# A change to a kernel

A Trainium2 kernel in Tile for eight cores. Each change is traced through the code before it is run; then its result is given, and at the end why.

## The inputs

From the reference program:

~~~python
kernel_name = 'mk_seq_preln_d2_jaxref_r4_9c5523'
~~~

The reference program's inputs, by name, type and shape, before any split over the cores:

~~~text
L0_attn_x: bfloat16 [16, 512, 256]
L0_attn_Wq: bfloat16 [256, 256]
L0_attn_bq: bfloat16 [256]
L0_attn_Wk: bfloat16 [256, 256]
L0_attn_bk: bfloat16 [256]
L0_attn_Wv: bfloat16 [256, 256]
L0_attn_bv: bfloat16 [256]
L0_attn_Wo: bfloat16 [256, 256]
L0_attn_bo: bfloat16 [256]
L0_ffn_W_r: bfloat16 [256, 256]
L0_ffn_W_k: bfloat16 [256, 256]
L0_ffn_W_v: bfloat16 [256, 256]
L0_ffn_mu_r: bfloat16 [256]
L0_ffn_mu_k: bfloat16 [256]
L1_attn_q_w: bfloat16 [256, 256]
L1_attn_k_w: bfloat16 [256, 256]
L1_attn_v_w: bfloat16 [256, 256]
L1_attn_o_w: bfloat16 [256, 256]
L1_ffn_wf: bfloat16 [256, 256]
L1_ffn_uf: bfloat16 [256, 256]
L1_ffn_bf: bfloat16 [256]
L1_ffn_wi: bfloat16 [256, 256]
L1_ffn_ui: bfloat16 [256, 256]
L1_ffn_bi: bfloat16 [256]
L1_ffn_wc: bfloat16 [256, 256]
L1_ffn_uc: bfloat16 [256, 256]
L1_ffn_bc: bfloat16 [256]
L1_ffn_wo: bfloat16 [256, 256]
L1_ffn_uo: bfloat16 [256, 256]
L1_ffn_bo: bfloat16 [256]
L1_ffn_in_c: bfloat16 [256]
~~~

## The kernel

This version passes the check below. Parts that the changes do not touch are left out, as marked.

~~~python
import ml_dtypes
import numpy as np
import concourse.bass as bass
from concourse import mybir
from concourse.libnrt import ArmIdentity
from concourse.replica_groups import get_dma_mask_from_physical
BF = mybir.dt.bfloat16
F32 = mybir.dt.float32
ACT = mybir.ActivationFunctionType
OP = mybir.AluOpType
EPS = 1e-5
GROUPS = [list(range(8))]
EXP_SHIFT = -40.0
REC_LO = 1e-30
REC_HI = 1e25
WARM = 26
def input_shard_spec():
    return {}
def _constants():
    bf = ml_dtypes.bfloat16
    ident = np.eye(128, dtype=np.float32)
    p = np.arange(128)[:, None]
# ... lines 23 to 48 left out
def kernel(tc, ins, outs):
    nc = tc.nc
    out = outs[0]
    V, S, G, T, SY = nc.vector, nc.scalar, nc.gpsimd, nc.tensor, nc.sync
    from contextlib import ExitStack
    with ExitStack() as outer:
        cp = outer.enter_context(tc.sbuf_pool(name="const", bufs=1))
        es = outer.enter_context(ExitStack())
        x2pool = es.enter_context(tc.sbuf_pool(name="x2pool", bufs=1))
        recs = cp.tile([128, 16, 16], F32, name="recs")
        flags = cp.tile([128, 8], F32, name="flags")
        V.memset(flags[:], 256.0)
        done = [0]
        wp = es.enter_context(tc.sbuf_pool(name="work", bufs=2))
        pp = es.enter_context(tc.sbuf_pool(name="pt", bufs=5))
        kmp = es.enter_context(tc.sbuf_pool(name="km", bufs=3))
        early = ExitStack()
        psS = es.enter_context(tc.psum_pool(name="psS", bufs=2))
        psV = es.enter_context(tc.psum_pool(name="psV", bufs=2))
        psM = es.enter_context(tc.psum_pool(name="psM", bufs=2))
        ep = early.enter_context(tc.sbuf_pool(name="early", bufs=1))
        def mm(o, l, r, start, stop):
            T.matmul(o, lhsT=l, rhs=r, start=start, stop=stop, skip_group_check=True)
        def in_order(insts):
            for a, b in zip(insts, insts[1:]):
                tc.add_manual_dep(b.ins, a.ins.name, mybir.DependencyInfo(mybir.DependencyClass.NoSync, mybir.DependencyReason.DATA))
# ... lines 75 to 77 left out
        pid = SY.partition_id()
        xin = {}
        x = ins["L0_attn_x"]
        def load_x(w):
            t = ep.tile([128, 1024], BF, name=f"x_{w}")
            src = x[bass.ds(pid + 8 * w, 1), :, :].rearrange("o (p q) c -> p (o q c)", q=4)
            SY.dma_start(out=t[:], in_=src)
            xin[w] = t[:].rearrange("p (q c) -> p q c", q=4)
        def load_w(name, eng):
            t = (cp if name in ("L1_attn_v_w", "L1_attn_o_w") else ep).tile([128, 2, 256], BF, name="w_" + name)
            eng.dma_start(out=t[:], in_=ins[name][:, :].rearrange("(k p) o -> p k o", p=128))
            return t
        csm = cp.tile([128, 140], BF, name="csm")
        load_x(0)
        S.dma_start(out=csm[:], in_=small_d[:, :])
        ident, m16, m32 = csm[:, 0:128], csm[:, 128:136], csm[:, 136:140]
        warm = cp.tile([128, 512], BF, name="warm")
        V.memset(warm[:], 0.0)
        wps = psS.tile([128, 2, 512], F32, name="s")
        for i in range(WARM):
            mm(wps[:, 0, :], warm[:, 0:128], warm[:], i == 0, i == WARM - 1)
        rows = cp.tile([128, 256], BF, name="rows")
        V.memset(rows[:], 0.0)
        ROW = ["L0_attn_bo", "L0_attn_bq", "L0_attn_bk", "L0_attn_bv", "L0_ffn_mu_r", "L0_ffn_mu_k", "L1_ffn_in_c",
               "L1_ffn_bo", "L1_ffn_bf", "L1_ffn_bi", "L1_ffn_bc"]
        def load_row(i, eng):
            eng.dma_start(out=rows[i:i + 1, :], in_=ins[ROW[i]][:].unsqueeze(0))
        wk0 = load_w("L0_attn_Wk", S)
        wq0 = load_w("L0_attn_Wq", SY)
        for i in (2, 1, 3, 4, 5):
            load_row(i, S)
        for i in (0, 6, 7, 8, 9, 10):
            load_row(i, G)
        wv0 = load_w("L0_attn_Wv", SY)
        wo0 = load_w("L0_attn_Wo", SY)
        nat = {}
# ... lines 114 to 116 left out
        wq1p = cp.tile([128, 2, 16, 32], BF, name="wq1p")
        wk1p = cp.tile([128, 2, 16, 32], BF, name="wk1p")
        for t, n in ((wq1p, "q_w"), (wk1p, "k_w")):
            G.memset(t[:], 0.0)
            for k in range(2):
                SY.dma_start(out=t[:, k, :, 0:16], in_=ins["L1_attn_" + n][k * 128:(k + 1) * 128, :].rearrange("p (h d) -> p h d", d=16))
        v1, o1 = [load_w("L1_attn_" + n, SY) for n in ("v_w", "o_w")]
        cbig = cp.tile([128, 2560], BF, name="cbig_sb")
        SY.dma_start(out=cbig[:], in_=big_d[:, :])
        cQ = cbig[:, 0:2048].rearrange("p (g n) -> p g n", g=4)
        cK = cbig[:, 2048:2560]
        for n in ("wf", "uf", "wi", "ui", "wc", "uc", "wo", "uo"):
            nat["L1_ffn_" + n] = load_w("L1_ffn_" + n, SY)
        crow = cp.tile([128, 256], BF, name="crow")
        V.memset(crow[:], 0.0)
        psR = psM.tile([128, 2, 16], BF, name="m")
        for k in range(2):
            T.transpose(out=psR[:, k, :], in_=rows[0:16, k * 128:(k + 1) * 128], identity=csm[0:16, 0:16])
        cols = cp.tile([128, 2, 16], F32, name="cols")
        S.activation(out=cols[:], in_=psR[:], func=ACT.Copy)
        colsb = cp.tile([128, 2, 16], BF, name="colsb")
        S.activation(out=colsb[:], in_=psR[:], func=ACT.Copy)
        mskf = cp.tile([128, 12], F32, name="mskf")
        V.tensor_copy(out=mskf[:], in_=csm[:, 128:140])
        def col(i, k):
            return cols[:, k, i:i + 1]
        sel = cp.tile([128, 5, 128], BF, name="sel")
        for j, (i, sc) in enumerate(((0, 1.0), (7, 1.0), (9, 0.5), (8, 0.5), (10, 1.0))):
            V.tensor_scalar(out=sel[:, j, :], in0=ident[:, i:i + 1].to_broadcast([128, 128]), scalar1=sc, scalar2=None, op0=OP.mult)
        e0 = sel[:, 0, :]
        mhalf = cp.tile([128, 4], F32, name="mhalf")
        G.memset(mhalf[:], -0.5)
        vaug = []
        for i in range(2):
            t = cp.tile([128, 4, 16, 17], BF, name=f"vaug{i}")
            G.memset(t[:, :, :, 16:17], 1.0)
            vaug.append(t)
        def layernorm(src, name, tight=False):
            xn = wp.tile([128, 4, 256], BF, name="xn")
            st = wp.tile([128, 4, 6], F32, name="st")
            mv = wp.tile([128, 4, 2], F32, name="mv")
            rs = wp.tile([128, 4], F32, name="rs")
            ve = wp.tile([128, 4], F32, name="ve")
            seq = []
            for q in (0, 2):
                for i in (q, q + 1):
                    seq.append(V.bn_stats(out=st[:, i, :], in_=src[:, i, :]))
                for i in (q, q + 1):
                    seq.append(V.bn_aggr(out=mv[:, i, :], in_=st[:, i, :]))
                seq.append(V.tensor_scalar(out=ve[:, q:q + 2], in0=mv[:, q:q + 2, 1], scalar1=EPS, scalar2=None, op0=OP.add))
                G.tensor_tensor(out=rs[:, q:q + 2], in0=ve[:, q:q + 2], in1=mhalf[:, 0:2], op=OP.pow)
            for q in range(4):
                seq.append(V.tensor_scalar(out=xn[:, q, :], in0=src[:, q, :], scalar1=mv[:, q, 0:1], scalar2=rs[:, q:q + 1],
                                           op0=OP.subtract, op1=OP.mult))
            if tight:
                in_order(seq)
            return xn
        def transpose_in(xn, wide=False):
            ps = psS.tile([128, 2, 1024], BF, name="s") if wide else psM.tile([128, 2, 512], BF, name="m")
            for q in range(4):
                for k in range(2):
                    T.transpose(out=ps[:, k, q * 128:(q + 1) * 128], in_=xn[:, q, k * 128:(k + 1) * 128], identity=ident)
            return ps
        def feat_plain(xn, wide=False):
            ps = transpose_in(xn, wide)
            t = wp.tile([128, 2, 512], BF, name="xnT")
            V.tensor_copy(out=t[:, 0, :], in_=ps[:, 0, 0:512])
            S.activation(out=t[:, 1, :], in_=ps[:, 1, 0:512], func=ACT.Copy)
            return t
        def feat_natural(xn):
            ps = transpose_in(xn)
            t = wp.tile([128, 2, 512], BF, name="xnT")
            V.tensor_copy(out=t[:].rearrange("p k (t q) -> p k q t", q=4), in_=ps[:].rearrange("p k (q t) -> p k q t", q=4))
            return t
        fbuf = []
        for i in range(2):
            t = cp.tile([128, 2, 514], BF, name=f"fbuf{i}")
            G.memset(t[:, :, 384:386], 0.0)
            fbuf.append(t)
        def feat_ffn(xn, w):
            ps = transpose_in(xn)
            t = fbuf[w]
            V.tensor_copy(out=t[:, :, 0:384], in_=ps[:, :, 0:384])
            V.tensor_copy(out=t[:, :, 386:514], in_=ps[:, :, 384:512])
            return t
        def make_v(xnT, wv, w):
            va = vaug[w]
            for half in range(2):
                ps = psM.tile([128, 2, 256], F32, name="m")
                for a in range(2):
                    kt = half * 2 + a
                    for k in range(2):
                        mm(ps[:, a, :], xnT[:, k, kt * 128:(kt + 1) * 128], wv[:, k, :], a == 0 and k == 0, a == 1 and k == 1)
                yield
                S.activation(out=va[:, half * 2:half * 2 + 2, :, 0:16], in_=ps[:].rearrange("p a (h d) -> p a h d", d=16), func=ACT.Copy)
                yield
        def qkv0(xnT, w):
            qT = ep.tile([128, 2, 512], BF, name=f"qT0_{w}")
            kT = ep.tile([128, 2, 512], BF, name=f"kT0_{w}")
            for g in range(2):
                ps = psM.tile([128, 512], F32, name="m")
                for k in range(2):
                    mm(ps[:], wk0[:, k, g * 128:(g + 1) * 128], xnT[:, k, :], k == 0, k == 1)
                V.tensor_scalar(out=kT[:, g, :], in0=ps[:], scalar1=col(2, g), scalar2=0.25, op0=OP.add, op1=OP.mult)
                ps = psM.tile([128, 512], F32, name="m")
                for k in range(2):
                    mm(ps[:], wq0[:, k, g * 128:(g + 1) * 128], xnT[:, k, :], k == 0, k == 1)
                if w == 0:
                    S.activation(out=qT[:, g, :], in_=ps[:], func=ACT.Identity, bias=col(1, g), scale=1.0)
                else:
                    V.tensor_scalar(out=qT[:, g, :], in0=ps[:], scalar1=col(1, g), scalar2=None, op0=OP.add)
                yield
            yield from make_v(xnT, wv0, w)
            groups = []
            for g in range(2):
                for half in range(2):
                    heads = [(8 * g + 4 * half + r, kT[:, g, :], qT[:, g, :], mskf[:, 4 * half + r:4 * half + r + 1]) for r in range(4)]
                    groups.append((heads, 4 * (2 * g + half)))
            g0[w] = groups
        def qkv1(xnT, w):
            qT = wp.tile([128, 4, 512], BF, name="qT1")
            kT = wp.tile([128, 4, 512], BF, name="kT1")
            for g in range(4):
                ps = psM.tile([128, 512], F32, name="m")
                for k in range(2):
                    mm(ps[:], T_["wk"][:, k, g * 4:(g + 1) * 4, :].rearrange("p h d -> p (h d)"), xnT[:, k, :], k == 0, k == 1)
                V.scalar_tensor_tensor(out=kT[:, g, :], in0=ps[:], scalar=0.25, in1=cK, op0=OP.mult, op1=OP.add)
                ps = psM.tile([128, 512], F32, name="m")
                for k in range(2):
                    mm(ps[:], T_["wq"][:, k, g * 4:(g + 1) * 4, :].rearrange("p h d -> p (h d)"), xnT[:, k, :], k == 0, k == 1)
                V.tensor_tensor(out=qT[:, g, :], in0=ps[:], in1=cQ[:, g, :], op=OP.add)
                yield
            yield from make_v(xnT, v1, w)
            groups = []
            for g in range(4):
                heads = [(4 * g + r, kT[:, g, :], qT[:, g, :], mskf[:, 8 + r:9 + r]) for r in range(4)]
                groups.append((heads, 4 * g))
            g1[w] = groups
        def half_T(o, oT, k):
            ps = psM.tile([128, 512], BF, name="m")
            for q in range(4):
                T.transpose(out=ps[:, q * 128:(q + 1) * 128], in_=o[:, q, k * 128:(k + 1) * 128], identity=ident)
            V.tensor_copy(out=oT[:, k, :], in_=ps[:])
        def attention(groups, va, causal, res, lead=60):
            o = wp.tile([128, 4, 256], BF, name="o")
            if causal:
                packs = [[(0, 0)], [(1, 0)], [(2, 0), (3, 256)]]
            else:
                packs = [[(kb, 0)] for kb in range(4)]
            oT = wp.tile([128, 2, 512], BF, name="oT")
            for heads, h0 in groups:
                km = kmp.tile([128, 4, 512], BF, name="km")
                for r in range(4):
                    V.tensor_scalar(out=km[:, r, :], in0=heads[r][1], scalar1=heads[r][3], scalar2=None, op0=OP.mult)
                pv = psV.tile([128, 4, 4, 17], F32, name="pv")
                todo = []
                first = [True]
                def flush(n, last):
                    while len(todo) > n:
                        blocks, pt, pair = todo.pop(0)
                        for kb, off in blocks:
                            for r2 in range(2):
                                r = 2 * pair + r2
                                h = heads[r][0]
                                for qt in range(kb if causal else 0, 4):
                                    c = off + (qt - (kb if causal else 0)) * 128
                                    fin = last and not todo and (kb, off) == blocks[-1] and r2 == 1 and qt == 3
                                    mm(pv[:, qt, r, :], pt[:, r2, c:c + 128], va[:, kb, h, :], first[0], fin)
                                    first[0] = False
                for blocks in packs:
                    for pair in range(2):
                        sp = psS.tile([128, 2, 512], F32, name="s")
                        pt = pp.tile([128, 2, 512], BF, name="pt")
                        hp = tc.high_priority(offset=lead)
                        hp.__enter__()
                        for r2 in range(2):
                            h, _, qA, _ = heads[2 * pair + r2]
                            kA = km[:, 2 * pair + r2, :]
                            for i, (kb, off) in enumerate(blocks):
                                q0 = 128 * kb if causal else 0
                                width = 512 - q0
                                mm(sp[:, r2, off:off + width], kA[:, kb * 128:(kb + 1) * 128], qA[:, q0:512],
                                   i == 0, i == len(blocks) - 1)
                        kb, off = blocks[-1]
                        W = off + (512 - 128 * kb if causal else 512)
                        S.activation(out=pt[:, :, 0:W], in_=sp[:, :, 0:W], func=ACT.Exp, bias=EXP_SHIFT, scale=1.0)
                        hp.__exit__(None, None, None)
                        if causal:
                            if len(blocks) == 1:
                                d = pt[:, :, 0:128]
                                pat = [[0, 2], [1, 128]]
                            else:
                                d = pt[:].rearrange("p r (a b) -> p r a b", b=256)[:, :, :, 0:128]
                                pat = [[0, 2], [0, 2], [1, 128]]
                            G.affine_select(out=d, in_=d, pattern=pat, compare_op=OP.is_ge, fill=0.0, base=0, channel_multiplier=-1)
                        todo.append((blocks, pt, pair))
                        flush(2, False)
                        yield
                flush(0, True)
                rec = recs[:, done[0], :].rearrange("p (a b) -> p a b", a=4)
                done[0] += 1
                V.reciprocal(out=rec, in_=pv[:, :, :, 16])
                V.tensor_tensor(out=o[:, :, h0 * 16:h0 * 16 + 64].rearrange("p q (h d) -> p q h d", h=4), in0=pv[:, :, :, 0:16], in1=rec.unsqueeze(3).to_broadcast([128, 4, 4, 16]), op=OP.mult)
                if h0 in (4, 12):
                    half_T(o, oT, h0 // 8)
            res.append(oT)
        def out_proj(oT, wo, natural, xsrc, xdst):
            for half in range(2):
                ps = psM.tile([128, 2, 256], F32, name="m")
                for k in range(2):
                    for a in range(2):
                        q = half * 2 + a
                        l = oT[:, k, :].rearrange("p (t q) -> p q t", q=4)[:, q, :] if natural else oT[:, k, q * 128:(q + 1) * 128]
                        mm(ps[:, a, :], l, wo[:, k, :], a == 0 and k == 0, a == 1 and k == 1)
                V.tensor_tensor(out=xdst[:, half * 2:half * 2 + 2, :], in0=xsrc[:, half * 2:half * 2 + 2, :], in1=ps[:], op=OP.add)
                yield
        def ffn(x1, w):
            xn = layernorm(x1, "f")
            for _ in range(4):
                yield
# ... lines 337 to 339 left out
            ka = wp.tile([128, 2, 512], BF, name="ka")
            for m in range(2):
                ps = psM.tile([128, 512], F32, name="m")
# ... lines 343 to 349 left out
                t = wp.tile([128, 512], BF, name="krelu")
# ... lines 351 to 355 left out
            x2 = x2pool.tile([128, 4, 256], F32, name=f"x2_{w}")
            for half in range(2):
                ps = psM.tile([128, 2, 256], F32, name="m")
# ... lines 359 to 364 left out
                th = wp.tile([128, 2, 256], F32, name="th")
                S.activation(out=th[:], in_=ps[:], func=ACT.Tanh, scale=0.5)
                ps2 = psM.tile([128, 2, 256], F32, name="m")
# ... lines 368 to 371 left out
                u = wp.tile([128, 2, 256], F32, name="u")
# ... lines 373 to 377 left out
        def wtrans(name):
            ps = psM.tile([128, 2, 256], BF, name="m")
            for ic in range(2):
                for oc in range(2):
                    T.transpose(out=ps[:, ic, oc * 128:(oc + 1) * 128], in_=nat[name][:, oc, ic * 128:(ic + 1) * 128], identity=ident)
            return ps
        def wT_scaled(name, scale):
            ps = wtrans(name)
            t = cp.tile([128, 2, 256], BF, name="T_" + name)
            nc.vector.tensor_scalar(out=t[:], in0=ps[:], scalar1=scale, scalar2=None, op0=OP.mult)
            return t
        shift_t = cp.tile([128, 1], F32, name="shift_t")
        G.memset(shift_t[:], EXP_SHIFT)
        g0, g1, x2s, T_ = {}, {}, {}, {}
        omu = cp.tile([128, 2, 2], F32, name="omu")
        S.activation(out=omu[:], in_=cols[:, :, 4:6], func=ACT.Copy, scale=-1.0, bias=1.0)
        mus = {n: (cols[:, :, 4 + i], omu[:, :, i]) for i, n in enumerate("rk")}
        def wT_mu(name, n):
            ps = wtrans(name)
            res = []
            for i in range(2):
                t = cp.tile([128, 2, 256], BF, name=f"T{i}_" + name)
                for k in range(2):
                    V.tensor_scalar(out=t[:, k, :], in0=ps[:, k, :], scalar1=mus[n][i][:, k:k + 1], scalar2=None, op0=OP.mult)
                res.append(t)
            return res
        def prep0():
            ps = psM.tile([1, 256], F32, name="m")
            for k in range(2):
                mm(ps[:], colsb[:, k, 3:4], wo0[:, k, :], k == 0, k == 1)
            V.tensor_tensor(out=crow[0:1, :], in0=ps[:], in1=rows[0:1, :], op=OP.add)
            ps = psM.tile([128, 256], F32, name="m")
            mm(ps[:], e0, crow[:], True, True)
            crb = cp.tile([128, 256], F32, name="crb")
            V.tensor_copy(out=crb[:], in_=ps[:])
            T_["crb"] = crb
            for w in range(2):
                xc = ep.tile([128, 4, 256], F32, name=f"x1_{w}")
                G.tensor_tensor(out=xc[:], in0=xin[w], in1=crb[:].unsqueeze(1).to_broadcast([128, 4, 256]), op=OP.add)
                xcs[w] = xc
            T_["wq"], T_["wk"] = wq1p, wk1p
# ... lines 419 to 422 left out
            T_["v"] = wT_scaled("L0_ffn_W_v", 0.5)
            yield
        xn0 = layernorm(xin[0], "a", tight=True)
        for _ in qkv0(feat_plain(xn0, wide=True), 0):
            pass
        def side1():
            xn1 = layernorm(xin[1], "a")
            yield
            t = feat_plain(xn1)
            yield
            yield from qkv0(t, 1)
            yield from prep0()
            yield from wl_prep()
        WL = {}
        xcs = {}
        def wl_prep():
            for n, sc in (("wf", 0.5), ("uf", 0.25), ("wi", 0.5), ("ui", 0.25), ("wc", 1.0), ("uc", 0.5), ("wo", 1.0), ("uo", 0.5)):
                WL[n] = wT_scaled("L1_ffn_" + n, sc)
                yield
        def post0(o, w):
            x1 = xcs[w]
            yield from out_proj(o, wo0, False, x1, x1)
            yield from ffn(x1, w)
            yield
            xn = layernorm(x2s[w], "b")
            for _ in range(4):
                yield
            xnT = feat_natural(xn)
            yield
            yield
            yield from qkv1(xnT, w)
        def chain(*gens):
            for g in gens:
                yield from g
        def weave(main, side, nside, nmain):
            done = 0
            for i, _ in enumerate(main):
                while done < nside and done * nmain < (i + 1) * nside:
                    if next(side, "end") == "end":
                        done = nside
                        break
                    done += 1
            for _ in side:
                pass
        oA0, oB0, oA1, oB1 = [], [], [], []
        weave(attention(g0[0], vaug[0], False, oA0, 60), side1(), 22, 30)
        weave(attention(g0[1], vaug[1], False, oB0, 60), post0(oA0[0], 0), 33, 30)
        weave(attention(g1[0], vaug[0], True, oA1, 60), post0(oB0[0], 1), 33, 14)
        wl = WL
        WX = [wl[n] for n in ("wi", "wf", "wc")]
        WU = [wl[n] for n in ("ui", "uf", "uc")]
        xr, xr2T = {}, {}
        early.close()
        lp = es.enter_context(tc.sbuf_pool(name="late", bufs=1))
        redo_path = False
        def keep_warm(pool, name, rhs, n):
            ps = pool.tile([128, 512], F32, name=name)
            for i in range(n):
                mm(ps[:], warm[:, 0:128], rhs, i == 0, i == n - 1)
        def fin1(o, w):
            xs = wp.tile([128, 4, 256], BF, name="xs")
            r = cp.tile([128, 1024], BF, name=f"xr_{w}")
            with tc.collective(replica_groups=GROUPS, shared_outs=[r[:]], sems=2) as cc:
                op = out_proj(o, o1, True, x2s[w], xs)
                n = []
                for half in range(2):
                    next(op)
                    hs = slice(half * 512, (half + 1) * 512)
                    n.append(cc.remote_dma_broadcast_einops(r[:, hs], xs[:].rearrange("p q c -> p (q c)")[:, hs], remote_sem=cc.sems[half],
                                                            rearrange="R (S p) f -> S (R p) f", sizes={"S": 8, "p": 16}))
                for half in range(2):
                    cc.wait_inc(cc.sems[half], n[half], acquire=[r[:, half * 512:(half + 1) * 512]])
            if w == 1 and not redo_path:
                keep_warm(psS, "s", xs[:].rearrange("p q c -> p (q c)")[:, 0:512], 7)
            xr[w] = r[:].rearrange("p (q c) -> p q c", q=4)
            yield
        def recv_ln(w):
            xn = layernorm(xr[w], "c", tight=w == 1)
            yield
            ps = transpose_in(xn, wide=w == 1)
            t = x2pool.tile([128, 2, 512], BF, name=f"xr2T_{w}")
            V.tensor_copy(out=t[:, 0, :], in_=ps[:, 0, 0:512])
            if w == 1:
                S.activation(out=t[:, 1, :], in_=ps[:, 1, 0:512], func=ACT.Copy)
            else:
                V.tensor_copy(out=t[:, 1, :], in_=ps[:, 1, :])
            xr2T[w] = t
            yield
        state = []
        def init_state(pool):
            sbf = pool.tile([128, 2, 64], BF, name="sbf_init")
            for k in range(2):
                sth = pool.tile([128, 4, 64], F32, name=f"sth_init{k}")
                S.activation(out=sth[:, 3, :], in_=col(6, k).to_broadcast([128, 64]), func=ACT.Copy, scale=2.0)
                S.activation(out=sbf[:, k, :], in_=col(6, k).to_broadcast([128, 64]), func=ACT.Copy, scale=2.0)
                state.append((sth, sbf[:, k, :]))
        init_state(cp)
        def scan_step(w, tl):
            ps = psM.tile([128, 2, 3, 64], F32, name="m")
            xt = xr2T[w][:].rearrange("p k (q t r) -> p k q t r", q=4, t=8)[:, :, :, tl, :]
            late = w == 1 and tl == 0
            n_mm = [0]
            def acc(o_, l_, r_):
                n_mm[0] += 1
                mm(o_, l_, r_, n_mm[0] == 1, n_mm[0] == 30)
            def x_part():
                for k in range(2):
                    for h in range(2):
                        for m in range(3):
                            acc(ps[:, h, m, :].rearrange("p (q r) -> p q r", q=4), WX[m][:, k, h * 128:(h + 1) * 128], xt[:, k, :, :])
            if not late:
                x_part()
            for h in range(2):
                for m in range(3):
                    acc(ps[:, h, m, :], rows[:, h * 128:(h + 1) * 128], sel[:, 2 + m, 0:64])
            for k in range(2):
                for h in range(2):
                    for m in range(3):
                        acc(ps[:, h, m, :], WU[m][:, k, h * 128:(h + 1) * 128], state[k][1])
            if late:
                x_part()
            last = w == 1 and tl == 7
            if last and not redo_path:
                keep_warm(psM, "m", state[1][1].unsqueeze(1).to_broadcast([128, 8, 64]), 6)
            prod = wp.tile([128, 2, 2, 64], F32, name="prod")
            nb = wp.tile([128, 2, 64], BF, name="nb")
            seq = []
            for h in range(2):
                th = state[h][0]
                S.activation(out=th[:, 0:3, :], in_=ps[:, h, :, :], func=ACT.Tanh)
                seq.append(V.scalar_tensor_tensor(out=prod[:, h, :, :], in0=th[:, 0:2, :], scalar=1.0, in1=th[:, 2:4, :], op0=OP.add, op1=OP.mult))
                if not last:
                    seq.append(V.scalar_tensor_tensor(out=nb[:, h, :], in0=prod[:, h, 1, :], scalar=0.5, in1=prod[:, h, 0, :], op0=OP.mult, op1=OP.add))
            if last:
                V.scalar_tensor_tensor(out=nb[:], in0=prod[:, :, 1, :], scalar=0.5, in1=prod[:, :, 0, :], op0=OP.mult, op1=OP.add)
            for h in range(2):
                nt = None
                if not last:
                    nt = wp.tile([128, 4, 64], F32, name=f"sth{h}{tl % 2}")
                    seq.append(V.scalar_tensor_tensor(out=nt[:, 3, :], in0=prod[:, h, 1, :], scalar=0.5, in1=prod[:, h, 0, :], op0=OP.mult, op1=OP.add))
                state[h] = (nt, nb[:, h, :], nb)
            if w == 1:
                in_order(seq)
        def tailgen(o, w):
            yield from fin1(o, w)
            yield from recv_ln(w)
            for t in range(8):
                scan_step(w, t)
                yield
        weave(attention(g1[1], vaug[1], True, oB1, 60), tailgen(oA1[0], 0), 14, 20)
        for _ in tailgen(oB1[0], 1):
            pass
        ev = [lp.tile([128, 8, 1024], BF, name=f"every{w}") for w in range(2)]
        for w in range(2):
            for r in range(1, 8):
                G.memset(ev[w][:, r, :], 0.0)
        yps = []
        for w in range(2):
            ps = psS.tile([128, 4, 256], F32, name="s")
            for q in range(4):
                for k in range(2):
                    mm(ps[:, q, :], xr2T[w][:, k, q * 128:(q + 1) * 128], wl["wo"][:, k, :], q % 2 == 0 and k == 0, False)
                mm(ps[:, q, :], sel[:, 1, :], rows[:], False, False)
            yps.append(ps)
        zb = cp.tile([128, 2, 4, 8, 16], BF, name="zb")
        zsrc = state[0][2][:].rearrange("p k (q r) -> p k q r", q=4)
        for half in range(2):
            hs = slice(2 * half, 2 * half + 2)
            for k in range(2):
                V.tensor_copy(out=zb[:, k, hs, :, :], in_=zsrc[:, k, hs, :].unsqueeze(2).to_broadcast([128, 2, 8, 16]))
        for w in range(2):
            for half in range(2):
                hs = slice(2 * half, 2 * half + 2)
                for q in (2 * half, 2 * half + 1):
                    for k in range(2):
                        z = zb[:, k, q, :, :].rearrange("p a b -> p (a b)")
                        mm(yps[w][:, q, :], z, wl["uo"][:, k, :], False, q % 2 == 1 and k == 1)
                th = wp.tile([128, 2, 256], BF, name="oth")
                S.activation(out=th[:], in_=yps[w][:, hs, :], func=ACT.Tanh)
                V.tensor_tensor(out=ev[w][:, 0, half * 512:(half + 1) * 512].rearrange("p (q c) -> p q c", q=2), in0=th[:],
                                in1=xr[w][:, hs, :], op=OP.add)
        phys = {a.logical: a for a in (ArmIdentity(k, n=128) for k in range(128))}
        inlo = lp.tile([128, 256], F32, name="inlo")
        inhi = lp.tile([128, 256], F32, name="inhi")
        rv = recs[:].rearrange("p a b -> p (a b)")
        V.tensor_scalar(out=inlo[:], in0=rv, scalar1=REC_LO, scalar2=None, op0=OP.is_ge)
        V.scalar_tensor_tensor(out=inhi[:], in0=rv, scalar=REC_HI, in1=inlo[:], op0=OP.is_le, op1=OP.mult)
        V.tensor_reduce(out=flags[:, 0:1], in_=inhi[:], axis=mybir.AxisListType.X, op=OP.add)
        chunks = [(w, slice(half * 512, (half + 1) * 512)) for w in range(2) for half in range(2)]
        with tc.collective(replica_groups=GROUPS, shared_outs=[ev[0][:, 1:8, :], ev[1][:, 1:8, :], flags[:, 1:8]], sems=5) as cc:
            for arm in tc.SwitchCoreId([mybir.EngineType.Pool], n=128):
# ... lines 614 to 616 left out
                if me:
                    cc.remote_dma(flags[:, me:me + 1], flags[:, 0:1], remote_sem=cc.sems[4], pid=dst.pnc, routing_id=dst.rid,
                                  dma_engine_mask=get_dma_mask_from_physical(arm.pa.phys, dst.phys))
                    for c, (w, cs) in enumerate(chunks):
                        cc.remote_dma(ev[w][:, me, cs], ev[w][:, 0, cs], remote_sem=cc.sems[c], pid=dst.pnc, routing_id=dst.rid,
                                      dma_engine_mask=get_dma_mask_from_physical(arm.pa.phys, dst.phys))
                else:
                    cc.wait_entry_barrier(synchronizes=[ev[0][:, 1:8, :], ev[1][:, 1:8, :], flags[:, 1:8]])
                    n = sum(bin(get_dma_mask_from_physical(phys[base + r].pa.phys, dst.phys)).count("1") for r in range(1, 8))
# ... lines 626 to 629 left out
        def rows_of(w, t, r):
            return out[8 * w + t, :, :].rearrange("(r p q) c -> p r (q c)", r=8, p=16)[:, r, :]
        def own(w, cs, e):
            e.dma_start(out=out[8 * w:8 * w + 8, 0:64, :].rearrange("t (p q) c -> t p (q c)", p=16)[:, :, cs], in_=ev[w][:, 0, cs])
        def theirs(w, cs):
            for t in range(8):
                e = SY if t % 2 == 0 else S
                e.dma_start(out=rows_of(w, t, slice(1, 8))[:, :, cs], in_=ev[w][16 * t:16 * t + 16, 1:8, cs])
# ... lines 638 to 645 left out
        fmin = lp.tile([128, 1], F32, name="fmin")
        good = lp.tile([128, 1], BF, name="good")
        ones = lp.tile([128, 1], BF, name="ones")
        bad = cp.tile([1, 1], mybir.dt.int32, name="bad")
        V.memset(ones[:], 1.0)
        V.tensor_reduce(out=fmin[:], in_=flags[:], axis=mybir.AxisListType.X, op=OP.min)
        V.tensor_scalar(out=good[:], in0=fmin[:], scalar1=255.5, scalar2=None, op0=OP.is_ge)
        ps = psM.tile([1, 1], F32, name="m")
        mm(ps[:], good[:], ones[:], True, True)
        V.tensor_scalar(out=bad[:], in0=ps[:], scalar1=127.5, scalar2=None, op0=OP.is_lt)
        es.close()
        redo = nc.values_load(bad[0:1, 0:1], min_val=0, max_val=1)
        def attention_exact(groups, va, causal, o):
            for heads, h0 in groups:
                km = kmp.tile([128, 4, 512], BF, name="km")
                for r in range(4):
                    V.tensor_scalar(out=km[:, r, :], in0=heads[r][1], scalar1=heads[r][3], scalar2=None, op0=OP.mult)
                for r in range(4):
                    h, _, qA, _ = heads[r]
                    for qt in range(4):
                        nb = qt + 1 if causal else 4
                        n = 128 * nb
                        sp = psS.tile([128, 512], F32, name="sx")
                        mm(sp[:, 0:n], qA[:, qt * 128:(qt + 1) * 128], km[:, r, 0:n], True, True)
                        sc = wp.tile([128, 512], F32, name="sc")
# ... lines 671 to 674 left out
                        mx = wp.tile([128, 1], F32, name="mx")
                        V.tensor_reduce(out=mx[:], in_=sc[:, 0:n], axis=mybir.AxisListType.X, op=OP.max)
                        V.tensor_scalar(out=mx[:], in0=mx[:], scalar1=-1.0, scalar2=None, op0=OP.mult)
                        pq = wp.tile([128, 512], BF, name="pq")
                        S.activation(out=pq[:, 0:n], in_=sc[:, 0:n], func=ACT.Exp, bias=mx[:, 0:1], scale=1.0)
                        tp = psS.tile([128, 4, 128], BF, name="tp")
                        for kb in range(nb):
                            T.transpose(out=tp[:, kb, :], in_=pq[:, kb * 128:(kb + 1) * 128], identity=ident)
                        pT = wp.tile([128, 4, 128], BF, name="pT")
                        V.tensor_copy(out=pT[:, 0:nb, :], in_=tp[:, 0:nb, :])
                        pv = psS.tile([128, 17], F32, name="pvx")
                        for kb in range(nb):
                            mm(pv[:], pT[:, kb, :], va[:, kb, h, :], kb == 0, kb == nb - 1)
                        rc = wp.tile([128, 1], F32, name="rc")
                        V.reciprocal(out=rc[:], in_=pv[:, 16:17])
                        V.tensor_scalar(out=o[:, qt, h * 16:h * 16 + 16], in0=pv[:, 0:16], scalar1=rc[:, 0:1], scalar2=None, op0=OP.mult)
        def drain(gen):
            for _ in gen:
                pass
        x3d = nc.dram_tensor("x3_redo", [16, 512, 256], BF, kind="Internal")
        redo_path = True
        with tc.If(redo != 0), ExitStack() as rs:
# ... lines 697 to 703 left out
            with tc.For_i(0, 16, 1) as b:
                xt_ = ep.tile([128, 4, 256], BF, name="xb")
# ... lines 706 to 708 left out
                x1 = ep.tile([128, 4, 256], F32, name="x1")
                V.tensor_tensor(out=x1[:], in0=xt_[:], in1=T_["crb"][:].unsqueeze(1).to_broadcast([128, 4, 256]), op=OP.add)
                o = wp.tile([128, 4, 256], BF, name="o")
                attention_exact(g0[0], vaug[0], False, o)
                oT = wp.tile([128, 2, 512], BF, name="oT")
# ... lines 714 to 719 left out
                o = wp.tile([128, 4, 256], BF, name="o")
                attention_exact(g1[0], vaug[0], True, o)
                oT = wp.tile([128, 2, 512], BF, name="oT")
                for k in range(2):
                    half_T(o, oT, k)
                xs = wp.tile([128, 4, 256], BF, name="xs")
                drain(out_proj(oT, o1, True, x2s[0], xs))
                SY.dma_start(out=x3d[bass.ds(b, 1), :, :].rearrange("o (p q) c -> p (o q c)", q=4), in_=xs[:].rearrange("p q c -> p (q c)"))
            with tc.For_i(0, 512, 64) as j:
                for w in range(2):
                    xr_ = ep.tile([128, 1024], BF, name=f"xr_redo{w}")
# ... lines 731 to 741 left out
                for w in range(2):
                    fo = ep.tile([128, 1024], BF, name=f"fo_redo{w}")
                    for half in range(2):
                        ps = psM.tile([128, 2, 256], F32, name="m")
# ... lines 746 to 752 left out
                        th = wp.tile([128, 2, 256], BF, name="oth")
# ... lines 754 to 759 left out
~~~

## The check

Each version is built for the chip and then run in the instruction-level simulator with its race detector on. The run must end, and the outputs must be finite and agree with the reference within bounds. A version can fail by a data race, a semaphore race, a deadlock, NaN or inf, wrong values, a read of memory that it has not written, or a refusal by the build. The simulator fills memory that was never written with NaN and refuses most reads of bytes that still belong to an earlier tile. Tile gives a tile its slot at its first write; tiles of one tag take their slots in the order in which the code first writes them, while other ready work may be reordered; a deadlock over slots is found when the kernel is built. The race detector takes semaphore waits and drains, with what follows from them, as order. Queue order serves between TensorE's matmuls and transposes, except in the row-tile case below; on another engine it does not order a compute instruction's write after an earlier compute instruction's read, whatever the distance. It also counts as data races, when nothing orders them, two engines on one PSUM bank and 32-partition quadrant, reads included; two matmuls from different row tiles of one tiling mode into one bank and quadrant; and two Pool instructions in which different Q7 cores both read or both write the same 16 partitions, the cores being counted from each operand's start partition. A wait on an engine's compute instruction covers its earlier compute instructions. Most reads of SBUF or PSUM bytes last written under another tensor's name are refused, padding included.

## Change 1, to the kernel above

~~~diff
--- before.py
+++ after.py
@@ -68,7 +68,7 @@
         psM = es.enter_context(tc.psum_pool(name="psM", bufs=2))
         ep = early.enter_context(tc.sbuf_pool(name="early", bufs=1))
         def mm(o, l, r, start, stop):
-            T.matmul(o, lhsT=l, rhs=r, start=start, stop=stop, skip_group_check=True)
+            return T.matmul(o, lhsT=l, rhs=r, start=start, stop=stop, skip_group_check=True)
         def in_order(insts):
             for a, b in zip(insts, insts[1:]):
                 tc.add_manual_dep(b.ins, a.ins.name, mybir.DependencyInfo(mybir.DependencyClass.NoSync, mybir.DependencyReason.DATA))
@@ -101,13 +101,13 @@
         ROW = ["L0_attn_bo", "L0_attn_bq", "L0_attn_bk", "L0_attn_bv", "L0_ffn_mu_r", "L0_ffn_mu_k", "L1_ffn_in_c",
                "L1_ffn_bo", "L1_ffn_bf", "L1_ffn_bi", "L1_ffn_bc"]
         def load_row(i, eng):
-            eng.dma_start(out=rows[i:i + 1, :], in_=ins[ROW[i]][:].unsqueeze(0))
+            return eng.dma_start(out=rows[i:i + 1, :], in_=ins[ROW[i]][:].unsqueeze(0))
         wk0 = load_w("L0_attn_Wk", S)
         wq0 = load_w("L0_attn_Wq", SY)
-        for i in (2, 1, 3, 4, 5):
+        for i in (2, 1, 4, 5, 3, 0):
             load_row(i, S)
-        for i in (0, 6, 7, 8, 9, 10):
-            load_row(i, G)
+        mhalf = cp.tile([128, 4], F32, name="mhalf")
+        G.memset(mhalf[:], -0.5)
         wv0 = load_w("L0_attn_Wv", SY)
         wo0 = load_w("L0_attn_Wo", SY)
         nat = {}
@@ -129,12 +129,12 @@
             nat["L1_ffn_" + n] = load_w("L1_ffn_" + n, SY)
         crow = cp.tile([128, 256], BF, name="crow")
         V.memset(crow[:], 0.0)
-        psR = psM.tile([128, 2, 16], BF, name="m")
+        psR = psM.tile([128, 2, 6], BF, name="m")
         for k in range(2):
-            T.transpose(out=psR[:, k, :], in_=rows[0:16, k * 128:(k + 1) * 128], identity=csm[0:16, 0:16])
-        cols = cp.tile([128, 2, 16], F32, name="cols")
+            T.transpose(out=psR[:, k, :], in_=rows[0:6, k * 128:(k + 1) * 128], identity=csm[0:6, 0:6])
+        cols = cp.tile([128, 2, 6], F32, name="cols")
         S.activation(out=cols[:], in_=psR[:], func=ACT.Copy)
-        colsb = cp.tile([128, 2, 16], BF, name="colsb")
+        colsb = cp.tile([128, 2, 6], BF, name="colsb")
         S.activation(out=colsb[:], in_=psR[:], func=ACT.Copy)
         mskf = cp.tile([128, 12], F32, name="mskf")
         V.tensor_copy(out=mskf[:], in_=csm[:, 128:140])
@@ -144,14 +144,13 @@
         for j, (i, sc) in enumerate(((0, 1.0), (7, 1.0), (9, 0.5), (8, 0.5), (10, 1.0))):
             V.tensor_scalar(out=sel[:, j, :], in0=ident[:, i:i + 1].to_broadcast([128, 128]), scalar1=sc, scalar2=None, op0=OP.mult)
         e0 = sel[:, 0, :]
-        mhalf = cp.tile([128, 4], F32, name="mhalf")
-        G.memset(mhalf[:], -0.5)
         vaug = []
         for i in range(2):
             t = cp.tile([128, 4, 16, 17], BF, name=f"vaug{i}")
             G.memset(t[:, :, :, 16:17], 1.0)
             vaug.append(t)
-        def layernorm(src, name, tight=False):
+        tight_end, pows = [None], []
+        def layernorm(src, name, tight=False, after=None):
             xn = wp.tile([128, 4, 256], BF, name="xn")
             st = wp.tile([128, 4, 6], F32, name="st")
             mv = wp.tile([128, 4, 2], F32, name="mv")
@@ -164,24 +163,33 @@
                 for i in (q, q + 1):
                     seq.append(V.bn_aggr(out=mv[:, i, :], in_=st[:, i, :]))
                 seq.append(V.tensor_scalar(out=ve[:, q:q + 2], in0=mv[:, q:q + 2, 1], scalar1=EPS, scalar2=None, op0=OP.add))
-                G.tensor_tensor(out=rs[:, q:q + 2], in0=ve[:, q:q + 2], in1=mhalf[:, 0:2], op=OP.pow)
+                p_ = G.tensor_tensor(out=rs[:, q:q + 2], in0=ve[:, q:q + 2], in1=mhalf[:, 0:2], op=OP.pow)
+                pows.append(p_)
             for q in range(4):
                 seq.append(V.tensor_scalar(out=xn[:, q, :], in0=src[:, q, :], scalar1=mv[:, q, 0:1], scalar2=rs[:, q:q + 1],
                                            op0=OP.subtract, op1=OP.mult))
             if tight:
-                in_order(seq)
+                in_order(([after] if after else []) + seq)
+                tight_end[0] = seq[-1]
             return xn
         def transpose_in(xn, wide=False):
-            ps = psS.tile([128, 2, 1024], BF, name="s") if wide else psM.tile([128, 2, 512], BF, name="m")
+            if wide:
+                ps = [psM.tile([128, 512], BF, name="m"), psS.tile([128, 512], BF, name="s")]
+            else:
+                both = psM.tile([128, 2, 512], BF, name="m")
+                ps = [both[:, 0, :], both[:, 1, :]]
             for q in range(4):
                 for k in range(2):
-                    T.transpose(out=ps[:, k, q * 128:(q + 1) * 128], in_=xn[:, q, k * 128:(k + 1) * 128], identity=ident)
-            return ps
+                    T.transpose(out=ps[k][:, q * 128:(q + 1) * 128], in_=xn[:, q, k * 128:(k + 1) * 128], identity=ident)
+            if wide:
+                return [p[:] for p in ps]
+            return both
         def feat_plain(xn, wide=False):
             ps = transpose_in(xn, wide)
             t = wp.tile([128, 2, 512], BF, name="xnT")
-            V.tensor_copy(out=t[:, 0, :], in_=ps[:, 0, 0:512])
-            S.activation(out=t[:, 1, :], in_=ps[:, 1, 0:512], func=ACT.Copy)
+            ps = ps if wide else [ps[:, 0, :], ps[:, 1, :]]
+            V.tensor_copy(out=t[:, 0, :], in_=ps[0])
+            S.activation(out=t[:, 1, :], in_=ps[1], func=ACT.Copy)
             return t
         def feat_natural(xn):
             ps = transpose_in(xn)
@@ -257,6 +265,7 @@
             for q in range(4):
                 T.transpose(out=ps[:, q * 128:(q + 1) * 128], in_=o[:, q, k * 128:(k + 1) * 128], identity=ident)
             V.tensor_copy(out=oT[:, k, :], in_=ps[:])
+        lastpt, exps = [None], []
         def attention(groups, va, causal, res, lead=60):
             o = wp.tile([128, 4, 256], BF, name="o")
             if causal:
@@ -299,8 +308,9 @@
                                    i == 0, i == len(blocks) - 1)
                         kb, off = blocks[-1]
                         W = off + (512 - 128 * kb if causal else 512)
-                        S.activation(out=pt[:, :, 0:W], in_=sp[:, :, 0:W], func=ACT.Exp, bias=EXP_SHIFT, scale=1.0)
+                        e_ = S.activation(out=pt[:, :, 0:W], in_=sp[:, :, 0:W], func=ACT.Exp, bias=EXP_SHIFT, scale=1.0)
                         hp.__exit__(None, None, None)
+                        exps.append(e_)
                         if causal:
                             if len(blocks) == 1:
                                 d = pt[:, :, 0:128]
@@ -310,6 +320,7 @@
                                 pat = [[0, 2], [0, 2], [1, 128]]
                             G.affine_select(out=d, in_=d, pattern=pat, compare_op=OP.is_ge, fill=0.0, base=0, channel_multiplier=-1)
                         todo.append((blocks, pt, pair))
+                        lastpt[0] = pt
                         flush(2, False)
                         yield
                 flush(0, True)
@@ -423,10 +434,13 @@
             T_["v"] = wT_scaled("L0_ffn_W_v", 0.5)
             yield
         xn0 = layernorm(xin[0], "a", tight=True)
+        head_end = tight_end[0]
+        late_rows = [load_row(i, G) for i in (6, 7, 8, 9, 10)]
+        in_order([pows[1], late_rows[0]])
         for _ in qkv0(feat_plain(xn0, wide=True), 0):
             pass
         def side1():
-            xn1 = layernorm(xin[1], "a")
+            xn1 = layernorm(xin[1], "a", tight=True, after=head_end)
             yield
             t = feat_plain(xn1)
             yield
@@ -478,11 +492,13 @@
         def keep_warm(pool, name, rhs, n):
             ps = pool.tile([128, 512], F32, name=name)
             for i in range(n):
-                mm(ps[:], warm[:, 0:128], rhs, i == 0, i == n - 1)
+                mm(ps[:, 0:rhs.shape[-1]], warm[:, 0:128], rhs, i == 0, i == n - 1)
         def fin1(o, w):
             xs = wp.tile([128, 4, 256], BF, name="xs")
             r = cp.tile([128, 1024], BF, name=f"xr_{w}")
             with tc.collective(replica_groups=GROUPS, shared_outs=[r[:]], sems=2) as cc:
+                if w == 1 and not redo_path:
+                    keep_warm(psS, "s", lastpt[0][:, 0, 0:256], 5)
                 op = out_proj(o, o1, True, x2s[w], xs)
                 n = []
                 for half in range(2):
@@ -501,22 +517,29 @@
             yield
             ps = transpose_in(xn, wide=w == 1)
             t = x2pool.tile([128, 2, 512], BF, name=f"xr2T_{w}")
-            V.tensor_copy(out=t[:, 0, :], in_=ps[:, 0, 0:512])
+            ps = ps if w == 1 else [ps[:, 0, :], ps[:, 1, :]]
+            V.tensor_copy(out=t[:, 0, :], in_=ps[0])
             if w == 1:
-                S.activation(out=t[:, 1, :], in_=ps[:, 1, 0:512], func=ACT.Copy)
+                S.activation(out=t[:, 1, :], in_=ps[1], func=ACT.Copy)
             else:
-                V.tensor_copy(out=t[:, 1, :], in_=ps[:, 1, :])
+                V.tensor_copy(out=t[:, 1, :], in_=ps[1])
             xr2T[w] = t
             yield
         state = []
         def init_state(pool):
+            ps = psM.tile([128, 2, 16], BF, name="m")
+            for k in range(2):
+                T.transpose(out=ps[:, k, :], in_=rows[0:16, k * 128:(k + 1) * 128], identity=csm[0:16, 0:16])
+            inc = pool.tile([128, 2], F32, name="inc")
+            V.tensor_copy(out=inc[:], in_=ps[:, :, 6])
             sbf = pool.tile([128, 2, 64], BF, name="sbf_init")
             for k in range(2):
                 sth = pool.tile([128, 4, 64], F32, name=f"sth_init{k}")
-                S.activation(out=sth[:, 3, :], in_=col(6, k).to_broadcast([128, 64]), func=ACT.Copy, scale=2.0)
-                S.activation(out=sbf[:, k, :], in_=col(6, k).to_broadcast([128, 64]), func=ACT.Copy, scale=2.0)
+                for o_ in (sth[:, 3, :], sbf[:, k, :]):
+                    V.tensor_scalar(out=o_, in0=inc[:, k:k + 1].to_broadcast([128, 64]), scalar1=2.0, scalar2=None, op0=OP.mult)
                 state.append((sth, sbf[:, k, :]))
         init_state(cp)
+        lastmm, newest = {}, [None]
         def scan_step(w, tl):
             ps = psM.tile([128, 2, 3, 64], F32, name="m")
             xt = xr2T[w][:].rearrange("p k (q t r) -> p k q t r", q=4, t=8)[:, :, :, tl, :]
@@ -524,7 +547,7 @@
             n_mm = [0]
             def acc(o_, l_, r_):
                 n_mm[0] += 1
-                mm(o_, l_, r_, n_mm[0] == 1, n_mm[0] == 30)
+                newest[0] = mm(o_, l_, r_, n_mm[0] == 1, n_mm[0] == 30)
             def x_part():
                 for k in range(2):
                     for h in range(2):
@@ -539,11 +562,11 @@
                 for h in range(2):
                     for m in range(3):
                         acc(ps[:, h, m, :], WU[m][:, k, h * 128:(h + 1) * 128], state[k][1])
+            if w == 1 and tl >= 6:
+                lastmm[7 - tl] = newest[0]
             if late:
                 x_part()
             last = w == 1 and tl == 7
-            if last and not redo_path:
-                keep_warm(psM, "m", state[1][1].unsqueeze(1).to_broadcast([128, 8, 64]), 6)
             prod = wp.tile([128, 2, 2, 64], F32, name="prod")
             nb = wp.tile([128, 2, 64], BF, name="nb")
             seq = []
@@ -551,7 +574,8 @@
                 th = state[h][0]
                 S.activation(out=th[:, 0:3, :], in_=ps[:, h, :, :], func=ACT.Tanh)
                 seq.append(V.scalar_tensor_tensor(out=prod[:, h, :, :], in0=th[:, 0:2, :], scalar=1.0, in1=th[:, 2:4, :], op0=OP.add, op1=OP.mult))
-                if not last:
+            if not last:
+                for h in range(2):
                     seq.append(V.scalar_tensor_tensor(out=nb[:, h, :], in0=prod[:, h, 1, :], scalar=0.5, in1=prod[:, h, 0, :], op0=OP.mult, op1=OP.add))
             if last:
                 V.scalar_tensor_tensor(out=nb[:], in0=prod[:, :, 1, :], scalar=0.5, in1=prod[:, :, 0, :], op0=OP.mult, op1=OP.add)
@@ -576,14 +600,18 @@
         for w in range(2):
             for r in range(1, 8):
                 G.memset(ev[w][:, r, :], 0.0)
-        yps = []
+        yps = {}
         for w in range(2):
-            ps = psS.tile([128, 4, 256], F32, name="s")
-            for q in range(4):
-                for k in range(2):
-                    mm(ps[:, q, :], xr2T[w][:, k, q * 128:(q + 1) * 128], wl["wo"][:, k, :], q % 2 == 0 and k == 0, False)
-                mm(ps[:, q, :], sel[:, 1, :], rows[:], False, False)
-            yps.append(ps)
+            seq = [lastmm[w]]
+            for half in range(2):
+                ps = (psS if w == 0 else psV).tile([128, 2, 256], F32, name="s" if w == 0 else "pv")
+                for a in range(2):
+                    q = 2 * half + a
+                    for k in range(2):
+                        seq.append(mm(ps[:, a, :], xr2T[w][:, k, q * 128:(q + 1) * 128], wl["wo"][:, k, :], a == 0 and k == 0, False))
+                    seq.append(mm(ps[:, a, :], sel[:, 1, :], rows[:], False, False))
+                yps[w, half] = ps
+            in_order(seq)
         zb = cp.tile([128, 2, 4, 8, 16], BF, name="zb")
         zsrc = state[0][2][:].rearrange("p k (q r) -> p k q r", q=4)
         for half in range(2):
@@ -596,9 +624,9 @@
                 for q in (2 * half, 2 * half + 1):
                     for k in range(2):
                         z = zb[:, k, q, :, :].rearrange("p a b -> p (a b)")
-                        mm(yps[w][:, q, :], z, wl["uo"][:, k, :], False, q % 2 == 1 and k == 1)
+                        mm(yps[w, half][:, q % 2, :], z, wl["uo"][:, k, :], False, q % 2 == 1 and k == 1)
                 th = wp.tile([128, 2, 256], BF, name="oth")
-                S.activation(out=th[:], in_=yps[w][:, hs, :], func=ACT.Tanh)
+                S.activation(out=th[:], in_=yps[w, half][:], func=ACT.Tanh)
                 V.tensor_tensor(out=ev[w][:, 0, half * 512:(half + 1) * 512].rearrange("p (q c) -> p q c", q=2), in0=th[:],
                                 in1=xr[w][:, hs, :], op=OP.add)
         phys = {a.logical: a for a in (ArmIdentity(k, n=128) for k in range(128))}
~~~

### Trace

1. The diff, hunk by hunk.
- `mm` and `load_row` return the instruction.
- Row loads: 2, 1, 4, 5, 3, 0 stay early on `S`, and 6..10 leave this place. `mhalf` moves here from below.
- `psR`, `cols` and `colsb` shrink from 16 to 6 columns, and the transposes read `rows[0:6]`.
- `layernorm` gains `after`, `tight_end` and `pows`.
- Wide `transpose_in` returns two APs from two tiles (`psM` tag "m", `psS` tag "s"). Narrow returns one tile as before. `feat_plain` and `recv_ln` follow.
- `attention` records `lastpt` and `exps`.
- Rows 6..10 load on `G` after xn0, with an edge from `pows[1]`. xn1 becomes tight, behind `head_end`.
- `keep_warm` takes a width from `rhs`. A new call in `fin1` for w=1 reads `lastpt`.
- `init_state` makes its own transpose (`psM`) and a tile `inc`.
- `scan_step` records `lastmm`, drops its `keep_warm`, and reorders the `nb` operations.
- `yps` becomes four one-bank tiles: w=0 in `psS`, w=1 in `psV` tag "pv".

2. Rows: does every row still arrive before its reader? Early loads are {2,1,4,5,3,0}, so 0..5 are complete, and `late_rows` covers 6..10. Rows 11..127 come from `V.memset(rows[:], 0.0)`. The first transposes read `rows[0:6]`, all loaded before them in the code. In the printed lines, readers of rows 6..10 are `init_state` (`rows[0:16]`), the scan (`rows[:, h * 128:(h + 1) * 128]`) and the yps matmul with `rows[:]`. All are written after `late_rows`, so Tile sees the read after the write and waits for the DMA. `prep0` reads only `rows[0:1, :]`.

3. Transposes of 2-byte elements into PSUM: does 6 columns break the pair rule? The Trainium skill's PSUM page says a 2-byte transpose writes two slots as one word, right where runs are even and start on 4 bytes. k=0 starts at byte 0 and k=1 at 6*2 = 12, with 6 elements each. That is aligned and even. The new `init_state` tile has 16 per k, with starts 0 and 32. K is 6 or 16, starting at partition 0, so both use the first row strip. `csm[0:6, 0:6]` is a 6x6 identity.

4. Shrunk columns: which indices are used? `col(1,..)`, `col(2,..)`, `colsb[:, k, 3:4]`, `cols[:, :, 4:6]`, and `cols[:, :, 4 + i]` for i=0,1. The greatest is 5. The old `col(6, k)` is gone from `init_state`. Parts of ffn and the redo path are left out and not guessed at.

5. `init_state`: `V.tensor_copy(out=inc[:], in_=ps[:, :, 6])` reads bf16 from PSUM at bytes 12 and 44, element aligned, into fp32 SBUF. One PSUM input on VectorE is legal. Then `inc[:, k:k+1].to_broadcast([128, 64])` times 2.0 fills `sth[:, 3, :]` and `sbf[:, k, :]`. This is the same value as before, since the rows are bf16. `sth[:, 0:3]` is written by Tanh before it is read. The `psM` tile is read once and released.

6. Wide `transpose_in`: the two tiles are [128, 512] bf16, 1 KiB each, in slots of one bank (psM) and two banks (psS). Eight transposes write all 512 columns of each, and the readers take exactly these. `V` reads one bank and `S` another, so there is no shared bank. For xn0, psM order is `psR`, then this tile, then the `qkv0` tiles; the third waits for a free slot, and if it takes that of `psR`, it waits for the reads of `psR` by `cols` and `colsb`, which depend on the early row DMAs and `csm`. In psS it is the second tile after `wps`. Could this be circular? No: `psR` needs `rows` and `csm`, nothing from xn0. Narrow callers `feat_natural` (`ps[:]`) and `feat_ffn` (`ps[:, :, 0:384]`) still get a tile.

7. Manual edges: could they form a cycle? `in_order` points from an earlier to a later instruction of the trace in every new use. `pows[1]` is the q=2 pow of xn0, as xn0 is the first layernorm, and `late_rows[0]` is traced after it. `head_end` is the last normalise of xn0, traced before xn1. xn1's chain has all stats before the normalises, and the pows on `G` need only `ve`, which lies earlier in the chain. Both ends of the row edge are issued from Pool. The edges are NoSync and add no semaphores; real data dependences remain traced separately. All slot constraints also run in trace order, so no cycle forms.

8. `mhalf`: the memset now comes before every `layernorm` and is the only writer of that name. [128, 2] on GpSimd, elementwise, each core on its own partitions.

9. New `keep_warm(psS, "s", lastpt[0][:, 0, 0:256], 5)`: are those bytes written? The last `attention` run before `tailgen(.., 1)` is g1[1], causal. Its last pack is [(2,0),(3,256)]: width 256 at off 0 and 128 at off 256, so W = 256 + 512 - 384 = 384. Exp writes 0:384 of both r, and `affine_select` rewrites 0:128 and 256:384 in place. 0:256 is thus written. No later "pt" tile is made, and `pp` closes only at `es.close()`. `ps[:, 0:256]` matches the rhs width. The 7-matmul call has rhs width 512, as before. Nothing reads the result. The call sits in the collective block beside `out_proj`'s matmuls and touches no shared output.

10. `scan_step`: order of the chain is now prod0, prod1, nb0, nb1, nt0, nt1. nb0 needs prod0, nb1 needs prod1, and prod1 needs Tanh of h=1, which depends on no `nb` of this step. No cycle. At tl=7 seq holds prod0 and prod1, and the joint nb follows by data. Removing the last `keep_warm` removes a psM tile that nobody read.

11. `lastmm`: for w=1, tl=6 gives key 1 and tl=7 gives key 0. `newest[0]` is set by `acc` just before, since `late` holds only at tl=0. Both keys exist before `seq = [lastmm[w]]`.

12. `yps`: [128, 2, 256] fp32 is 2048 bytes, one bank. Trips for one half: a=0,k=0 starts and clears the bank; a=0,k=1 accumulates; the bias row accumulates; a=1,k=0 has start False on cleared bits, so it overwrites; the rest accumulate. The order matters because the start clears the whole bank. Later z matmuls add to `yps[w, half][:, q % 2, :]`: q=0,1 for half 0, q=2,3 for half 1. Stop falls at q odd, k=1. Tanh reads the whole tile, all 512 columns written. Was stale "pv" padding exposed? The old pv fills 1088 bytes, but the new tile is written over all 2048 before its read.

13. Slots for `yps`: two "s" slots for w=0, two "pv" slots for w=1. Earlier holders are the two `keep_warm` tiles, the w=1 transposes and the final attention's pv, all with completed readers. No later psS or psV tile is made before `es.close()`; the flag sum uses psM. PSUM totals 4 + 2 + 2 = 8 banks, unchanged. w=1's matmuls may run before w=0's, on other banks, which is harmless. The uo stage cannot begin before the wo stage of the same tile by data dependence.

14. Redo path: lines are left out. `init_state` there, if called, would use `psM`, `rows` and `csm`; `rows` and `csm` live in `cp`. Printed lines show no user of a removed name.

15. Weighing: no fault was met. The riskiest new access is yps for w=1 in `psV`, hoisted by priority; it closes with `in_order(seq)` and the full-bank write. Remaining doubt lies in the unseen redo lines and in the builder's treatment of an edge onto a DMA. The forecast is that it passes.

Verdict before the run: it passes the check (chance of passing: 83 in 100).

### Result

The version passed the check.

## Why change 1 passed

A near version read memory that it had not written, or went out of bounds:

~~~text
concourse.bass_interp.WorkerFailure: Worker process crashed during simulation: 1 (exit code 1), 2 (exit code 1), 3 (exit code 1), 4 (exit code 1), 5 (exit code 1), 6 (exit code 1), 7 (exit code 1), 8 (exit code 1)
Worker 1 raised RuntimeError: Attempt to read data for sbuf tensor pt_2882 (id: 298) accessed memory that's potentially conflicting with
- pt_2828 (line 298, id: 293)
(The other workers' errors are in this exception's `raised`, and on stderr.)
~~~

From that version to this one:

~~~diff
--- before.py
+++ after.py
@@ -493,5 +493,5 @@
             ps = pool.tile([128, 512], F32, name=name)
             for i in range(n):
-                mm(ps[:], warm[:, 0:128], rhs, i == 0, i == n - 1)
+                mm(ps[:, 0:rhs.shape[-1]], warm[:, 0:128], rhs, i == 0, i == n - 1)
         def fin1(o, w):
             xs = wp.tile([128, 4, 256], BF, name="xs")
@@ -499,5 +499,5 @@
             with tc.collective(replica_groups=GROUPS, shared_outs=[r[:]], sems=2) as cc:
                 if w == 1 and not redo_path:
-                    keep_warm(psS, "s", lastpt[0][:, 0, :], 3)
+                    keep_warm(psS, "s", lastpt[0][:, 0, 0:256], 5)
                 op = out_proj(o, o1, True, x2s[w], xs)
                 n = []
~~~

The place that could most easily break is the new warm-up matmul in `fin1`, which reads `lastpt[0]`. That is the last `pt` tile of the last causal attention. Its final pack is `[(2, 0), (3, 256)]`, so `W` = 256 + 512 - 384 = 384, and `pt[:, :, 0:W]` fills only columns 0 to 383 of 512.

The call reads `lastpt[0][:, 0, 0:256]`, all written. `ps[:, 0:rhs.shape[-1]]` narrows the output to the same 256 columns.

The near version read `lastpt[0][:, 0, :]`, all 512. Its message says that a read of `pt_2882` conflicts with `pt_2828`. So the two tiles overlap in memory, and their ids, 298 and 293, are five apart, which fits one slot of a tag with `bufs=5`. Each causal group makes six tiles, with `W` 512, 512, 384, 384, 384, 384. The sixth of the last group therefore follows its first in the slot, and columns 384 to 511 still hold that one's exponentials.

The deciding rule is the check's: most reads of SBUF or PSUM bytes last written under another tensor's name are refused. It applies although nothing reads the matmul's result.

The other new reads are covered too: rows 0 to 5 are loaded before the first transpose, and each `yps` tile is fully written before its Tanh.

On a chip. No chip run of this version is shown, and a pass in the simulator leaves that open.

The trace in hindsight. The forecast was right. Step 9 decided it: it computed `W` = 384 and showed that columns 0 to 255 are written, while the near version read past that `W`.

Two false steps. Step 1 says that row 0 stays on `S`, but before the change `G` loaded it; nothing turned on this. Step 15 says "hoisted by priority". No printed line raises the priority of the `yps` matmuls; `seq = [lastmm[w]]` with `in_order(seq)` holds them behind a scan matmul. Step 15 also named that place as the riskiest, whereas the near run failed at the access of step 9.

The result settles, for the checker, the edge onto a DMA in step 7. Step 14 rested on left-out lines, and step 7 partly on a guess that slot constraints follow the code's order; the build's success fits that guess.

To carry over. When a filler matmul is pointed at an existing tile of a rotating pool, work out which columns the writes to that particular tile filled, and check that the read stays inside them even if its result is discarded.
